# A change to a kernel

A Trainium2 kernel in raw Bass for eight cores. Each change is traced through the code before it is run; then its result is given, and at the end why.

## The inputs

From the reference program:

~~~python
kernel_name = 'mk_seq_preln_d1_jaxref_1024_325dd4'
def setup_inputs(seed: int = 0):
    np.random.seed(seed)
    _w = jnp.asarray
    def _L0_attn_setup():
        import jax, jax.numpy as jnp
        import numpy as np
        DIM = 1024
        HEADS = 16
        GROUPS = 4
        DIM_HEAD = 64
        INNER = HEADS * DIM_HEAD
        KV_DIM = 2 * DIM_HEAD * GROUPS
        B, N = (4, 2048)
        EPS = 1e-06
        def _layernorm(x, scale, bias, eps=EPS):
            mu = jnp.mean(x, axis=-1, keepdims=True)
            var = jnp.mean(jnp.square(x - mu), axis=-1, keepdims=True)
            return (x - mu) * jax.lax.rsqrt(var + eps) * scale + bias
        key = jax.random.key(seed)
        ks = jax.random.split(key, 10)
        lecun = lambda k, shape: jax.random.normal(k, shape, jnp.float32) * (1.0 / np.sqrt(shape[0]))
        return {'x': jax.random.normal(ks[0], (B, N, DIM), jnp.float32), 'ln_scale': jnp.ones((DIM,), jnp.float32), 'ln_bias': jnp.zeros((DIM,), jnp.float32), 'Wq': lecun(ks[1], (DIM, INNER)), 'Wkv': lecun(ks[2], (DIM, KV_DIM)), 'qn_scale': jnp.ones((DIM_HEAD,), jnp.float32), 'qn_bias': jnp.zeros((DIM_HEAD,), jnp.float32), 'kn_scale': jnp.ones((DIM_HEAD,), jnp.float32), 'kn_bias': jnp.zeros((DIM_HEAD,), jnp.float32), 'Wout': lecun(ks[3], (INNER, DIM))}
    _L0_attn_in = _L0_attn_setup()
    def _L0_ffn_setup():
        import jax, jax.numpy as jnp
        import numpy as np
        EMBED_DIM = 1024
        HIDDEN = 4 * EMBED_DIM
        BATCH, SEQ = (4, 4096)
        EPS = 1e-05
        def _quant_weight(w):
            s = jnp.clip(jnp.mean(jnp.abs(w)), EPS, None)
            wq = jnp.clip(jnp.round(w / s), -1.0, 1.0) * s
            return w + jax.lax.stop_gradient(wq - w)
        def _quant_act(x):
            scale = 127.0 / jnp.clip(jnp.max(jnp.abs(x), axis=-1, keepdims=True), EPS, None)
            xq = jnp.clip(jnp.round(x * scale), -128.0, 127.0) / scale
            return x + jax.lax.stop_gradient(xq - x)
        def _bitlinear(x, w):
            return jnp.einsum('bsi,oi->bso', _quant_act(x), _quant_weight(w))
        key = jax.random.key(seed)
        k1, k2, k3 = jax.random.split(key, 3)
        x = jax.random.normal(k1, (BATCH, SEQ, EMBED_DIM), dtype=jnp.float32)
        w1 = jax.random.normal(k2, (HIDDEN, EMBED_DIM), dtype=jnp.float32) * (1.0 / np.sqrt(EMBED_DIM))
        w2 = jax.random.normal(k3, (EMBED_DIM, HIDDEN), dtype=jnp.float32) * (1.0 / np.sqrt(HIDDEN))
        return {'x': x, 'w1': w1, 'w2': w2}
    _L0_ffn_in = _L0_ffn_setup()
    _d = {
        "L0_attn_x": _L0_attn_in["x"],
        "L0_attn_ln_scale": _L0_attn_in["ln_scale"],
        "L0_attn_ln_bias": _L0_attn_in["ln_bias"],
        "L0_attn_Wq": _L0_attn_in["Wq"],
        "L0_attn_Wkv": _L0_attn_in["Wkv"],
        "L0_attn_qn_scale": _L0_attn_in["qn_scale"],
        "L0_attn_qn_bias": _L0_attn_in["qn_bias"],
        "L0_attn_kn_scale": _L0_attn_in["kn_scale"],
        "L0_attn_kn_bias": _L0_attn_in["kn_bias"],
        "L0_attn_Wout": _L0_attn_in["Wout"],
        "L0_ffn_w1": _L0_ffn_in["w1"],
        "L0_ffn_w2": _L0_ffn_in["w2"],
    }
    _x0 = _d["L0_attn_x"]
    _d["L0_attn_x"] = jax.random.normal(jax.random.fold_in(jax.random.key(seed), 1), (16, 2048, 1024), dtype=_x0.dtype)
    del _x0
    return _d
~~~

## The kernel

This version passes the check below. Parts that the changes do not touch are left out, as marked.

~~~python
import numpy as np
import ml_dtypes
from contextlib import ExitStack
import concourse.bass as bass
import concourse.mybir as mybir
from concourse.bass_utils import run_bass_kernel_spmd
from concourse.alu_op_type import AluOpType as OP
F32 = mybir.dt.float32
BF16 = mybir.dt.bfloat16
F16 = mybir.dt.float16
F8 = mybir.dt.float8e4
AF = mybir.ActivationFunctionType
AX = mybir.AxisListType
NSEQ, N, D, NH, NG, DH, HID = 2, 2048, 1024, 16, 4, 64, 4096
NT = NSEQ * N // 128
# ... lines 16 to 23 stand in the diff
        self.order = {e: [] for e in ("pe", "act", "dve", "pool", "sp")}
        self.count = {}
        self.value = {}
        self.bank = {}
        self.due = []
        self.now = 0
    def put(self, engine, kind, *ix):
        name = kind + (str(ix[-1] % SLOTS[kind]) if kind in SLOTS else "")
        self.count[name] = self.count.get(name, 0) + 1
        self.value[(kind, *ix)] = (name, self.count[name] * (16 if kind in DMA else 1))
        self.order[engine].append((kind, *ix))
        if kind in PE_JOBS:
            self.bank[(kind, *ix)] = len(self.bank)
    def at(self, delay, engine, kind, *ix):
        self.due.append((self.now + delay, engine, kind, *ix))
# ... lines 39 to 49 left out
    def need(self, *job):
        if job not in self.value:
            self.flush(until=job)
        assert job in self.value, job
def make_plan():
    pl = Plan()
# ... lines 56 to 62 stand in the diff
        for T in range(4 * b, 4 * b + 4):
# ... lines 64 to 76 stand in the diff
            for t in range(T - 3, T + 1):
                put("dve", "KN", t)
# ... lines 79 to 81 left out
    def q(T, h):
# ... lines 83 to 86 left out
        if h == 1:
# ... lines 88 to 90 left out
            at(2, "dve", "QN", T)
    def qt(T):
# ... lines 93 to 104 stand in the diff
        put("dve", "WOE", T, h)
        if h == 1:
# ... lines 107 to 109 left out
    def yt(T):
# ... lines 111 to 125 left out
    def f2(T, h, k):
# ... lines 127 to 130 left out
        if k == 3:
            put("dve", "F2E", T, h)
# ... lines 133 to 139 stand in the diff
        return [(2.0, f2, T, h, k) for h in (0, 1) for k in range(4)]
    def HT(T):
        return [(0.6, ht, T, j) for j in range(4)]
    def Q(T):
        return [(2.0, q, T, h) for h in (0, 1)]
    def WO(T):
        return [(2.0, wo, T, h) for h in (0, 1)]
    def sg_user(i):
# ... lines 148 to 183 stand in the diff
        if b < 3:
            x_norm(b + 1)
            if b < 2:
# ... lines 187 to 207 stand in the diff
                jobs += [(0.0, x_norm, b)]
                if b < 7:
                    jobs += [(0.0, x_in, b + 1)]
# ... lines 211 to 254 stand in the diff
                i = 128 * p + 2 * k
# ... lines 256 to 272 stand in the diff
                spent += cost
                pos += 1
# ... lines 275 to 280 left out
        self.q, self.plan, self.sems, self.passed = q, plan, sems, {}
    def wait_ge(self, *job):
        name, value = self.plan.value[job]
        if self.passed.get(name, 0) < value:
            self.q.wait_ge(self.sems[name], value)
            self.passed[name] = value
def build_program(detect_races=True):
# ... lines 288 to 290 left out
    pl = make_plan()
    x_in = nc.dram_tensor("x", [NSEQ * N, D], F32, kind="ExternalInput").ap()
    wq_in = nc.dram_tensor("wq", [D, D], F32, kind="ExternalInput").ap()
    wkv_in = nc.dram_tensor("wkv", [D, 512], F32, kind="ExternalInput").ap()
    wout_in = nc.dram_tensor("wout", [D, D], F32, kind="ExternalInput").ap()
    w1t_in = nc.dram_tensor("w1t", [D, HID], F32, kind="ExternalInput").ap()
    w2t_in = nc.dram_tensor("w2t", [HID, D], F32, kind="ExternalInput").ap()
    ln2_in = nc.dram_tensor("ln2", [128, 16], F32, kind="ExternalInput").ap()
    qkn_in = nc.dram_tensor("qkn", [128, 4], F32, kind="ExternalInput").ap()
    qkr_in = nc.dram_tensor("qkr", [128, 256], F32, kind="ExternalInput").ap()
    idb_in = nc.dram_tensor("idb", [128, 128], BF16, kind="ExternalInput").ap()
    idh_in = nc.dram_tensor("idh", [128, 128], F16, kind="ExternalInput").ap()
# ... lines 303 to 316 stand in the diff
    V = sb("V", 2 * 4 * 16 * 65, BF16).rearrange("p (s g k d) -> p s g k d", s=2, g=4, k=16)
    QB = [sb(f"QB{i}", 4096, BF16) for i in range(2)]
# ... lines 319 to 327 stand in the diff
    YB = sb("YB", 1024, F32)
    YQ = YB.bitcast(F16)[:, 0:1024]
    YT = YB.bitcast(BF16)[:, 1024:2048].rearrange("p (c w) -> p c w", w=128)
# ... lines 331 to 342 stand in the diff
    idh = sb("c_idh", 128, F16)
# ... lines 344 to 356 stand in the diff
    bs3 = col("bs3", 12)
    mvx = col("mvx", 2 * NT)
# ... lines 359 to 365 stand in the diff
    ssq = col("ssq", 32)
    rq = col("rq", 32)
# ... lines 368 to 374 left out
    PS = es.enter_context(nc.psum_tensor("PS", [128, 2 * 1024], F32))[:].rearrange("p (k w) -> p k w", w=1024)
# ... lines 376 to 378 left out
    def bank(dt, *job):
        k = pl.bank[job] % 2
        return PA[:, 512 * k:512 * k + 512] if dt == F32 else \
            PA.bitcast(dt)[:, 1024 * k:1024 * k + 1024]
# ... lines 383 to 385 left out
    sems = {name: es.enter_context(nc.semaphore("m_" + name)) for name in pl.count}
# ... lines 387 to 390 left out
    def _(q):
        sp = Queue(q, pl, sems)
        for kind, *ix in pl.order["sp"]:
            if kind == "CONST":
                for dst, src in ((idb, idb_in), (idh, idh_in), (ones, ones_in), (ln2, ln2_in),
                                 (qkn, qkn_in), (qkr, qkr_in)):
# ... lines 397 to 438 stand in the diff
                q.dma_start(out=scr_x[b], in_=HT).then_inc(sems["SPL"], 16)
            elif kind == "LXT":
                b, = ix
                sp.wait_ge("SPL", b)
                if b == 1:
                    sp.wait_ge("KV", 31)
                else:
                    sp.wait_ge("S", 128 * (b - 1) - 1)
                q.dma_start(out=QB[b % 2], in_=scr_x[b]).then_inc(sems["LXT"], 16)
            elif kind == "WQS":
                sp.wait_ge("WQC", 3)
                q.dma_start(out=scr_wq, in_=WR).then_inc(sems["WQS"], 16)
            elif kind == "WOS":
                sp.wait_ge("WOC", 3)
                q.dma_start(out=scr_wo, in_=WOB).then_inc(sems["WOS"], 16)
            elif kind == "WRO":
# ... lines 455 to 465 stand in the diff
                sp.wait_ge("F2E", T, 1)
                q.dma_start(out=y_out[128 * T:128 * T + 128], in_=X2[:, T % 4]).then_inc(sems[f"OUT{T % 4}"], 16)
        for T in range(NT - 4, NT):
            sp.wait_ge("OUT", T)
    @blk.tensor
    def _(q):
        pe = Queue(q, pl, sems)
# ... lines 473 to 477 left out
        q.wait_ge(sems["CONST"], 96)
        for kind, *ix in pl.order["pe"]:
# ... lines 480 to 519 left out
                ins.then_inc(sems["XT"], 1)
# ... lines 521 to 531 left out
                ins.then_inc(sems["KV"], 1)
            elif kind == "KT":
# ... lines 534 to 537 left out
                for pr in (0, 1):
                    for t in range(4):
                        ins = q.transpose(out=o[:, 512 * pr + 128 * t:512 * pr + 128 * t + 128],
                                          in_=KH[:, t, 128 * pr:128 * pr + 128], identity=idb)
                ins.then_inc(sems["KT"], 1)
            elif kind == "Q":
                T, h = ix
                p, t = divmod(T, 4)
                free("Q", T, h)
                if p == 0:
# ... lines 548 to 557 stand in the diff
                                   rhs=WRc[:, c, 512 * h:512 * h + 512], start=(c == 0), stop=(c == 7))
                ins.then_inc(sems["Q"], 1)
            elif kind == "QT":
                T, = ix
                free("QT", T)
                pe.wait_ge("QN", T)
                o = bank(BF16, "QT", T)
                for c in range(8):
                    ins = q.transpose(out=o[:, 128 * c:128 * c + 128], in_=QH[:, T % 2, 128 * c:128 * c + 128],
                                      identity=idb)
                ins.then_inc(sems["QT"], 1)
# ... lines 569 to 588 stand in the diff
                T, = ix
                free("YT", T)
                pe.wait_ge("YQ", T)
                o = bank(F16, "YT", T)
                for c in range(8):
                    ins = q.transpose(out=o[:, 128 * c:128 * c + 128], in_=YQ[:, 128 * c:128 * c + 128],
                                      identity=idh)
                ins.then_inc(sems["YT"], 1)
# ... lines 597 to 605 left out
                ins.then_inc(sems["F1"], 1)
# ... lines 607 to 614 left out
                ins.then_inc(sems["HT"], 1)
            elif kind in ("F2", "F2+"):
                T, h, k = (*ix, 0) if kind == "F2" else ix
                if k == 0:
                    free("F2", T, h)
                    pe.wait_ge("HTE", T, 3)
                    pe.wait_ge("WT", 1, 15)
                o = bank(F32, "F2", T, h)
                for c in range(8 * k, 8 * k + 8):
                    ins = q.matmul(out=o, lhsT=HTc[:, c], rhs=W2[:, c, 512 * h:512 * h + 512],
                                   start=(c == 0), stop=(c == 31))
                if k == 3:
                    ins.then_inc(sems["F2"], 1)
            elif kind == "WS":
# ... lines 629 to 634 stand in the diff
    @blk.scalar
    def _(q):
        act = Queue(q, pl, sems)
        seq = [0]
        def then(ins):
            ins.then_inc(aseq, 1)
            seq[0] += 1
            q.wait_ge(aseq, seq[0])
        for kind, *ix in pl.order["act"]:
# ... lines 644 to 662 left out
            elif kind == "RX":
                b, = ix
                act.wait_ge("BN", 4 * b + 3)
                v = mvx[:, 8 * b:8 * b + 8].rearrange("p (t k) -> p t k", k=2)[:, :, 1]
# ... lines 667 to 672 stand in the diff
                act.wait_ge("KV", T)
                if T >= 4:
                    act.wait_ge("KN", T - 4)
                act.wait_ge("ONES", 0)
# ... lines 677 to 679 left out
                q.activation(out=KR[:, T % 4], in_=o[:, 0:256], func=AF.Copy).then_inc(sems["KVE"], 1)
# ... lines 681 to 687 left out
            elif kind == "RQ":
# ... lines 689 to 691 left out
                then(q.activation(out=o, in_=ssq[:, 16 * (T % 2):16 * (T % 2) + 16], func=AF.Ln,
                                  bias=cst[:, 1:2], scale=1.0 / 64))
                q.activation(out=o, in_=o, func=AF.Exp, scale=-0.5).then_inc(sems["RQ"], 1)
            elif kind == "R3":
# ... lines 696 to 698 left out
                then(q.activation(out=o, in_=mv3[:, 2 * T + 1:2 * T + 2], func=AF.Ln, bias=cst[:, 2:3]))
                q.activation(out=o, in_=o, func=AF.Exp, scale=-0.5).then_inc(sems["R3"], 1)
# ... lines 701 to 713 stand in the diff
        pool = Queue(q, pl, sems)
        for kind, *ix in pl.order["pool"]:
            if kind == "ONES":
                q.memset(wsum, 0.0)
# ... lines 718 to 730 stand in the diff
                if T >= 1:
                    pool.wait_ge("QRD", T - 1)
                q.tensor_tensor(out=XQ, in0=XS[:, T % 2], in1=XS[:, T % 2],
                                op=OP.mult).then_inc(sems["QSQ"], 1)
    @blk.vector
    def _(q):
        dve = Queue(q, pl, sems)
        seq = [0]
        def then(ins):
            ins.then_inc(vseq, 1)
            seq[0] += 1
            q.wait_ge(vseq, seq[0])
        q.wait_ge(sems["CONST"], 96)
        for kind, *ix in pl.order["dve"]:
            if kind == "NRM":
                u, = ix
# ... lines 747 to 753 stand in the diff
                dn = den[:, 8 * (u % 2):8 * (u % 2) + 8].rearrange("p (r t) -> p r t", t=4)
                then(q.reciprocal(out=dn, in_=acc[:, :, :, 64]))
                for r in (0, 1):
                    ins = q.tensor_tensor(out=AO[:, :, 128 * c + 64 * r:128 * c + 64 * r + 64],
                                          in0=acc[:, r, :, 0:64],
                                          in1=dn[:, r].unsqueeze(2).broadcast_to([128, 4, 64]), op=OP.mult)
                ins.then_inc(sems["NRM"], 1)
# ... lines 761 to 772 left out
            elif kind == "BNE":
# ... lines 774 to 777 left out
                then(q.scalar_tensor_tensor(out=gsum[:, 0:1], in0=gsum[:, 0:1], scalar=8.0, in1=gsum[:, 3:4],
                                            op0=OP.mult, op1=OP.add))
                q.tensor_scalar(out=nbnd, in0=gsum[:, 0:1], scalar1=-0.125 * 1.02, scalar2=-0.5,
# ... lines 781 to 792 stand in the diff
                b, t = divmod(T, 4)
                dve.wait_ge("RX", b)
# ... lines 795 to 801 stand in the diff
                dve.wait_ge("XT", b, j)
                if j == 0 and b >= 2:
                    dve.wait_ge("SPL", b - 1)
                    dve.wait_ge("KV", 4 * b - 1)
                o = bank(BF16, "XT", b, j)
                xn = QBc[0] if b == 0 else HTx
                for k in (0, 1):
                    c = 2 * j + k
# ... lines 810 to 815 stand in the diff
                k = T // 4 % 2 * 16 + T % 4 * 4
                q.tensor_reduce(out=ssk[:, k:k + 4], in_=KS[:, T % 2].rearrange("p (g d) -> p g d", d=64),
                                axis=AX.X, op=OP.add).then_inc(sems["KRD"], 1)
# ... lines 819 to 832 left out
            elif kind == "KTE":
# ... lines 834 to 836 left out
                q.tensor_scalar(out=K[:, s, :, 512 * k:512 * k + 512],
                                in0=bank(BF16, "KT", b).rearrange("p (g n) -> p g n", g=2),
                                scalar1=qkn[:, 2:3], scalar2=qkn[:, 3:4], op0=OP.mult,
                                op1=OP.add).then_inc(sems["KTE"], 1)
            elif kind == "QE":
                T, h = ix
# ... lines 843 to 850 stand in the diff
                T, = ix
                dve.wait_ge("QSQ", T)
                q.tensor_reduce(out=ssq[:, 16 * (T % 2):16 * (T % 2) + 16],
                                in_=XQ.rearrange("p (g d) -> p g d", d=64),
                                axis=AX.X, op=OP.add).then_inc(sems["QRD"], 1)
# ... lines 856 to 865 left out
                                op=OP.mult).then_inc(sems["QN"], 1)
            elif kind == "QTE":
# ... lines 868 to 870 left out
                if p == 0 and t == 0:
                    dve.wait_ge("KV", 3)
                q.tensor_scalar(out=QBc[p % 2][:, :, 128 * t:128 * t + 128],
                                in0=bank(BF16, "QT", T).rearrange("p (c w) -> p c w", w=128),
                                scalar1=qkn[:, 0:1], scalar2=qkn[:, 1:2], op0=OP.mult,
                                op1=OP.add).then_inc(sems["QTE"], 1)
# ... lines 877 to 891 stand in the diff
                T, = ix
# ... lines 893 to 932 left out
                q.tensor_scalar(out=H[:, 512 * n:512 * n + 512], in0=bank(F32, "F1", T, n), scalar1=c1[:, T:T + 1],
                                scalar2=None, op0=OP.mult).then_inc(sems["F1E"], 1)
# ... lines 935 to 950 left out
                                op1=OP.add).then_inc(sems["HQ"], 1)
# ... lines 952 to 958 left out
                q.tensor_scalar(out=HT[:, 1024 * j:1024 * j + 1024], in0=bank(F16, "HT", T, j), scalar1=-RND,
                                scalar2=None, op0=OP.add).then_inc(sems["HTE"], 1)
            elif kind == "F2E":
                T, h = ix
                dve.wait_ge("F2", T, h)
                dve.wait_ge("HQ", T)
                q.scalar_tensor_tensor(out=X2[:, T % 4, 512 * h:512 * h + 512], in0=bank(F32, "F2", T, h),
                                       scalar=c2[:, T:T + 1], in1=X2[:, T % 4, 512 * h:512 * h + 512],
                                       op0=OP.mult, op1=OP.add).then_inc(sems["F2E"], 1)
            elif kind == "WKC":
                i, = ix
# ... lines 970 to 976 stand in the diff
                                          axis=AX.X, op=OP.add)
                then(ins)
                then(q.tensor_scalar(out=wmean, in0=wmean, scalar1=1.0 / 64, scalar2=None, op0=OP.mult))
                for c in range(4):
                    q.tensor_tensor(out=WKV[:, 4 * i + c, 0:256].rearrange("p (g d) -> p g d", d=64),
                                    in0=w[:, c, 0:256].rearrange("p (g d) -> p g d", d=64),
# ... lines 983 to 999 stand in the diff
                r = wred[:, 16 * m:16 * m + 16]
                then(q.tensor_reduce(out=r[:, 0:1], in_=bank(F32, "WS", m)[:, 0:16], axis=AX.X, op=OP.add))
                then(q.tensor_scalar(out=r[:, 1:2], in0=r[:, 0:1], scalar1=1.0 / (D * HID), scalar2=1e-5,
                                     op0=OP.mult, op1=OP.max))
                q.tensor_scalar(out=r[:, 2:3], in0=r[:, 1:2], scalar1=1.0 / 127, scalar2=None, op0=OP.mult)
# ... lines 1005 to 1017 stand in the diff
                                     op0=OP.is_lt, saturate=False))
                q.scalar_tensor_tensor(out=dst, in0=src, scalar=wred[:, 16 * m + 3:16 * m + 4], in1=dst,
                                       op0=OP.is_gt, op1=OP.subtract, saturate=False).then_inc(sems["WT"], 1)
# ... lines 1021 to 1039 left out
        ln2=np.ascontiguousarray(np.concatenate(
            [np.asarray(L["L0_attn_ln_scale"], np.float32).reshape(8, 128).T,
             np.asarray(L["L0_attn_ln_bias"], np.float32).reshape(8, 128).T], axis=1)),
        qkn=np.ascontiguousarray(np.stack([np.tile(a, 2) for a in norms], axis=1)),
        qkr=np.ascontiguousarray(np.tile(np.concatenate(norms)[None], (128, 1))),
# ... lines 1045 to 1062 left out
~~~

## The check

Each version is built for the chip and then run in the instruction-level simulator with its race detector on. The run must end, and the outputs must be finite and agree with the reference within bounds. A version can fail by a data race, a semaphore race, a deadlock, NaN or inf, wrong values, a read of memory that it has not written, or a refusal by the build. The simulator fills memory that was never written with NaN and refuses most reads of bytes that still belong to an earlier tile.

## Change 1, to the kernel above

~~~diff
--- before.py
+++ after.py
@@ -16,8 +16,8 @@
 NB = NSEQ * N // 512
 RND = 1536.0
 TABLES = "natural_log_exp_and_others"
-SLOTS = {"SG": 2, "LX": 4, "OUT": 4}
-DMA = ("CONST", "SG", "LX", "OUT", "SPL", "LXT", "WRO", "WRQ", "WQS", "WOS")
+SLOTS = {"SG": 6, "SH": 4, "LK": 8, "LX": 4, "LAO": 2, "OUT": 4}
+DMA = ("CONST", "SG", "SH", "LK", "LX", "LAO", "AOS", "OUT", "SPL", "LXT", "WRO", "WRQ", "WQS", "WOS")
 PE_JOBS = ("XT", "KV", "KT", "Q", "QT", "AT", "WO", "YT", "F1", "HT", "F2", "WS")
 class Plan:
     def __init__(self):
@@ -56,7 +56,7 @@
     put, at = pl.put, pl.at
     def x_in(b):
         for T in range(4 * b, 4 * b + 4):
-            put("sp", "LX", T)
+            put("sp", "LK", T)
             put("dve", "BN", T)
         put("act", "RX", b)
     def x_norm(b):
@@ -64,13 +64,13 @@
             put("dve", "XN", T)
     def xt(b, j):
         put("pe", "XT", b, j)
-        put("dve", "XTE", b, j)
+        put("act" if b < 4 else "dve", "XTE", b, j)
         if j == 3 and b > 0:
             put("sp", "SPL", b)
     def kv(T):
         put("pe", "KV", T)
         put("act", "KVE", T)
-        put("pool", "KSQ", T)
+        put("dve", "KSQ", T)
         put("dve", "KRD", T)
         if T % 4 == 3:
             put("act", "RK", T // 4)
@@ -93,12 +93,13 @@
         pl.need("QN", T)
         put("pe", "QT", T)
         put("dve", "QTE", T)
+    def lao(T):
+        put("sp", "LAO", T)
     def at_(T):
-        pl.need("NRM", 8 * (T // 4) + 7)
         put("pe", "AT", T)
         put("dve", "ATE", T)
     def wo(T, h):
-        pl.need("LX", 32 + T)
+        pl.need("LX", T)
         if T and h == 0:
             pl.need("YQ", T - 1)
         put("pe", "WO", T, h)
@@ -133,7 +134,7 @@
             if h == 1:
                 put("sp", "OUT", T)
                 if T + 4 < NT:
-                    at(1, "sp", "LX", 36 + T)
+                    at(1, "sp", "LX", T + 4)
     def F1(T):
         return [(2.0, f1, T, n) for n in range(8)]
     def F2(T):
@@ -148,36 +149,48 @@
         if i < 2:
             return ("dve", "WKC", i)
         if i < 6:
-            return ("dve", "WQC", i - 2)
+            return ("pool", "WQC", i - 2)
         if i < 10:
             return ("act", "WOC", i - 6)
-        m, r = divmod(i - 10, 32)
-        return ("act", "WA", m, r) if r < 16 else ("dve", "WT", m, r - 16)
+        if i < 42:
+            return ("act" if i % 2 else "dve", "WA" if i % 2 else "WD", (i - 10) // 16, (i - 10) % 16)
+        return ("dve", "WT", 0, i - 42)
     def weights(i):
-        job = sg_user(i)
-        put(*job)
-        if job[1] == "WQC" and job[2] == 3:
-            put("sp", "WQS", 0)
-        if job[1] == "WOC" and job[2] == 3:
-            put("sp", "WOS", 0)
-        if job[1] == "WA" and job[3] == 15:
-            put("pe", "WS", job[2])
-            put("dve", "WSE", job[2])
-        if i + 2 < 74:
-            put("sp", "SG", i + 2)
+        if i < 58:
+            job = sg_user(i)
+            if job[1] == "WQC":
+                put("dve", "WQM", job[2])
+            put(*job)
+            if job[1] == "WQC" and job[2] == 3:
+                put("sp", "WQS", 0)
+            if job[1] == "WOC" and job[2] == 3:
+                put("sp", "WOS", 0)
+            if i in (25, 41):
+                put("pe", "WS", job[2])
+                put("dve", "WSE", job[2])
+            if i + 6 < 58:
+                put("sp", "SG", i + 6)
+            if i >= 54:
+                put("sp", "SH", i - 54)
+        else:
+            r = i - 58
+            put("dve", "WT", 1, r)
+            if r + 4 < 16:
+                put("sp", "SH", r + 4)
     put("sp", "CONST", 0)
-    put("sp", "SG", 0)
-    put("sp", "SG", 1)
     put("pool", "ONES", 0)
     put("dve", "BND", 0)
     put("act", "BNA", 0)
     put("dve", "BNE", 0)
     x_in(0)
+    put("sp", "SG", 0)
+    put("sp", "SG", 1)
     weights(0)
     weights(1)
     x_norm(0)
     x_in(1)
-    weights(2)
+    for i in range(2, 6):
+        put("sp", "SG", i)
     for b in range(4):
         for j in range(4):
             xt(b, j)
@@ -187,21 +200,22 @@
                 x_in(b + 2)
         for T in range(4 * b, 4 * b + 4):
             kv(T)
-        weights(3 + 2 * b)
+        weights(2 + b)
         kt(b)
-        if b < 3:
-            weights(4 + 2 * b)
     for T in range(4):
         for h in (0, 1):
             q(T, h)
         if T > 1:
             qt(T - 2)
+        weights(6 + T)
+        weights(10 + 2 * T)
+        weights(11 + 2 * T)
     qt(2)
     qt(3)
     x_in(4)
-    stream = 10
+    stream = 18
     tail = []
-    for p in range(NB + 1):
+    for p in range(NB + 2):
         jobs = []
         if p == 0:
             for b in range(4, 8):
@@ -211,44 +225,46 @@
                 jobs += [(0.6, xt, b, j) for j in range(4)]
                 jobs += [(2.0, kv, T) for T in range(4 * b, 4 * b + 4)]
                 jobs += [(0.6, kt, b)]
+        A = 4 * (p + 1)
+        if p < 2:
+            jobs += [(0.0, put, "sp", "LXT", p + 1)]
+            jobs += Q(A) + Q(A + 1) + Q(A + 2) + [(0.6, qt, A)] + Q(A + 3) + [(0.6, qt, A + t) for t in (1, 2, 3)]
+            if p == 1:
+                jobs += [(0.0, put, "sp", "WRO", 2), (0.0, lao, 0), (0.0, lao, 1)]
+                jobs += [(0.0, put, "sp", "LX", t) for t in range(4)]
         else:
-            T = 4 * (p - 1)
-            jobs += tail[:4] + [(0.6, at_, T)] + WO(T) + [(0.6, at_, T + t) for t in (1, 2, 3)]
-            jobs += [(0.6, yt, T)] + WO(T + 1) + F1(T) + tail[4:]
-            jobs += [(0.6, yt, T + 1)] + WO(T + 2) + F1(T + 1) + HT(T) + F2(T)
+            T = 4 * (p - 2)
+            jobs += tail[:4] + [(0.6, at_, T), (0.0, lao, T + 2)] + WO(T) + [(0.6, at_, T + 1), (0.0, lao, T + 3)]
+            jobs += [(0.6, yt, T)] + WO(T + 1) + F1(T) + tail[4:] + [(0.6, at_, T + 2)]
+            jobs += [(0.6, yt, T + 1)] + WO(T + 2) + F1(T + 1) + HT(T) + F2(T) + [(0.6, at_, T + 3)]
             jobs += [(0.6, yt, T + 2)] + WO(T + 3)
             if p < NB - 1:
-                jobs += [(0.0, put, "sp", "WRQ", p + 1), (0.0, put, "sp", "LXT", p + 1)]
+                jobs += [(0.0, put, "sp", "WRQ", p), (0.0, put, "sp", "LXT", p + 1)]
             jobs += F1(T + 2) + HT(T + 1) + F2(T + 1) + [(0.6, yt, T + 3)]
             if p < NB - 1:
-                A = T + 8
                 jobs += Q(A) + Q(A + 1) + Q(A + 2) + [(0.6, qt, A)] + Q(A + 3) + [(0.6, qt, A + 1)]
                 jobs += [(0.0, put, "sp", "WRO", p + 1)]
             jobs += F1(T + 3) + HT(T + 2) + F2(T + 2)
             if p < NB - 1:
                 jobs += [(0.6, qt, A + 2), (0.6, qt, A + 3)]
+            if p <= NB:
+                jobs += [(0.0, lao, T + 4), (0.0, lao, T + 5)]
             jobs += HT(T + 3)
             tail = F2(T + 3)
-            if p == NB:
+            if p == NB + 1:
                 jobs += tail
-        if p == 0:
-            jobs += [(0.0, put, "sp", "LXT", 1)]
-            jobs += Q(4) + Q(5) + Q(6) + [(0.6, qt, 4)] + Q(7) + [(0.6, qt, t) for t in (5, 6, 7)]
-            jobs += [(0.0, put, "sp", "WRO", 1)]
-            jobs += [(0.0, put, "sp", "LX", 32 + t) for t in range(4)]
         total = sum(j[0] for j in jobs)
         pos, spent, granted = 0, 0.0, 0.0
         bonus = 5.0
-        base = (total - (4 * bonus if 0 < p < NB else 0)) / 64
+        base = (total - (4 * bonus if 1 < p < NB else 0)) / 64
         for k in range(64):
             pl.now += 1
             gelu = any(d[2] == "GEL" and d[0] <= pl.now for d in pl.due)
             pl.flush()
-            if p == 0:
-                if stream < 74:
-                    weights(stream)
-                    stream += 1
-            granted += base + (bonus if gelu and p < NB else 0.0)
+            if p < 2 and k % 2 == 0 and stream < 74:
+                weights(stream)
+                stream += 1
+            granted += base + (bonus if gelu and 1 < p < NB else 0.0)
             mid = (spent + granted) / 2
             last = k == 63
             if p < NB:
@@ -256,17 +272,19 @@
                 for kt2 in (i, i + 1):
                     put("pe", "S", kt2)
                     put("act", "EXP", kt2)
-            while pos < len(jobs) and spent + jobs[pos][0] / 2 < mid and not (k == 0 and jobs[pos][1] == at_):
+            while pos < len(jobs) and spent + jobs[pos][0] / 2 < mid:
                 cost, fn, *args = jobs[pos]
                 fn(*args)
                 spent += cost
                 pos += 1
-            if p < NB or k == 0:
+            if p < NB or (p == NB and k == 0):
                 for kt2 in (128 * p + 2 * k - 2, 128 * p + 2 * k - 1):
                     if kt2 >= 0:
                         put("pe", "PV", kt2)
                         if kt2 % 16 == 15:
                             put("dve", "NRM", kt2 // 16)
+                        if kt2 % 128 == 127:
+                            put("sp", "AOS", kt2 // 128)
             while pos < len(jobs) and (last or spent + jobs[pos][0] / 2 < granted):
                 cost, fn, *args = jobs[pos]
                 fn(*args)
@@ -303,14 +321,16 @@
     ones_in = nc.dram_tensor("ones", [128, 128], F32, kind="ExternalInput").ap()
     y_out = nc.dram_tensor("y", [NSEQ * N, D], F32, kind="ExternalOutput").ap()
     scr_x = nc.dram_tensor("scr_x", [NB, 128, 4096], BF16).ap()
+    scr_ao = nc.dram_tensor("scr_ao", [NB, 128, 4096], BF16).ap()
     scr_wq = nc.dram_tensor("scr_wq", [128, 8192], BF16).ap()
     scr_wo = nc.dram_tensor("scr_wo", [128, 8192], BF16).ap()
     def sb(name, width, dt):
         return es.enter_context(nc.sbuf_tensor(name, [128, width], dt))[:]
-    W1 = sb("W1", 8 * HID, F8).rearrange("p (c w) -> p c w", w=HID)
+    W1f = sb("W1", 8 * HID, F8)
+    W1 = W1f.rearrange("p (c w) -> p c w", w=HID)
+    WOB = W1f.bitcast(BF16)[:, 8192:16384]
     W2f = sb("W2", 32 * D, F8)
     W2 = W2f.rearrange("p (c w) -> p c w", w=D)
-    WOB = W2f.bitcast(BF16)[:, 0:8192]
     WR = sb("WR", 8192, BF16)
     WRc = WR.rearrange("p (c w) -> p c w", w=D)
     K = sb("K", 2 * 2 * N, BF16).rearrange("p (s g n) -> p s g n", s=2, g=2)
@@ -319,9 +339,12 @@
     QBc = [a.rearrange("p (c w) -> p c w", w=512) for a in QB]
     WKV = QBc[1]
     P = sb("P", 4 * 1024, BF16).rearrange("p (k w) -> p k w", w=1024)
-    AO = sb("AO", 4 * 1024, BF16).rearrange("p (t w) -> p t w", w=1024)
+    AOf = sb("AO", 4 * 1024, BF16)
+    AO = AOf.rearrange("p (t w) -> p t w", w=1024)
     XS = sb("XS", 2 * 1024, F32).rearrange("p (k w) -> p k w", w=1024)
-    AOT = XS.rearrange("p k w -> p (k w)").bitcast(BF16).rearrange("p (t c w) -> p t c w", t=4, c=8)
+    XSb = XS.rearrange("p k w -> p (k w)").bitcast(BF16)
+    AOL = XSb[:, 0:2048].rearrange("p (k w) -> p k w", w=1024)
+    AOT = XSb[:, 2048:4096].rearrange("p (k c w) -> p k c w", k=2, c=8)
     XQ = sb("XQ", 1024, F32)
     X2 = sb("X2", 4 * 1024, F32).rearrange("p (k w) -> p k w", w=1024)
     XC = sb("XC", 1024, F32)
@@ -331,12 +354,15 @@
     KR = YB.rearrange("p (k w) -> p k w", w=256)
     KS = XC.rearrange("p (k w) -> p k w", w=256)
     H = sb("H", HID, F32)
-    SG = H.rearrange("p (k w) -> p k w", w=2048)
     HQ = sb("HQ", HID, F16)
     XN = HQ.bitcast(BF16).rearrange("p (t w) -> p t w", w=1024)
     HT = sb("HT", HID, BF16)
     HTc = HT.rearrange("p (c w) -> p c w", w=128)
     HTx = HT.rearrange("p (c w) -> p c w", w=512)
+    SG = [W2f.bitcast(F32)[:, 2048 * k:2048 * k + 2048] for k in range(4)] + \
+        [H[:, 2048 * k:2048 * k + 2048] for k in range(2)]
+    SH = [SG[4], SG[5], HQ.bitcast(F32), HT.bitcast(F32)]
+    XK = [X2[:, k] for k in range(4)] + [W1f.bitcast(F32)[:, 1024 * k:1024 * k + 1024] for k in range(4)]
     QH = sb("QH", 2 * 1024, BF16).rearrange("p (k w) -> p k w", w=1024)
     KH = QH[:, 0].rearrange("p (t w) -> p t w", w=256)
     idb = sb("c_idb", 128, BF16)
@@ -344,13 +370,13 @@
     ones = sb("c_ones", 128, F32)
     ln2 = sb("c_ln2", 16, F32)
     qkn = sb("c_qkn", 4, F32)
-    qkr = sb("c_qkr", 256, F32)
+    qkr = AOf.bitcast(F32)[:, 0:256]
     cols = {}
     def col(name, width):
         cols[name] = sb("s_" + name, width, F32)
         return cols[name]
     cst = col("cst", 3)
-    gtmp = col("gtmp", 256)
+    gtmp = AOf.bitcast(F32)[:, 256:512]
     gsum = col("gsum", 8)
     nbnd = col("nbnd", 1)
     bst = col("bst", 24).rearrange("p (k w) -> p k w", w=12)
@@ -359,7 +385,7 @@
     rx = col("rx", NT)
     wsum = col("wsum", 32)
     wmean = col("wmean", 16)
-    gmean = col("gmean", 32)
+    gmean = col("gmean", 128)
     wred = col("wred", 32)
     ssk = col("ssk", 32)
     rk = col("rk", 32)
@@ -397,42 +423,69 @@
                     q.dma_start(out=dst, in_=src).then_inc(sems["CONST"], 16)
             elif kind == "SG":
                 i, = ix
-                slot = SG[:, i % 2]
+                slot = SG[i % 6]
+                if 6 <= i < 8:
+                    sp.wait_ge("WKC", i - 6)
+                elif 8 <= i < 12:
+                    sp.wait_ge("WQC", i - 8)
+                elif 12 <= i < 16:
+                    sp.wait_ge("WOC", i - 12)
+                elif 16 <= i < 48:
+                    sp.wait_ge("WA" if i % 2 else "WD", (i - 16) // 16, (i - 16) % 16)
+                elif i >= 48:
+                    sp.wait_ge("WT", 0, i - 48)
                 if i < 2:
                     q.dma_start(out=slot.rearrange("p (c w) -> p c w", w=512),
                                 in_=wkv_in[512 * i:512 * i + 512].rearrange("(c p) w -> p c w", p=128)
-                                ).then_inc(sems[f"SG{i % 2}"], 16)
-                    continue
-                if i < 4:
-                    sp.wait_ge("WKC", i - 2)
-                elif i < 8:
-                    sp.wait_ge("WQC", i - 4)
-                elif i < 12:
-                    sp.wait_ge("WOC", i - 8)
-                elif (i - 12) % 32 < 16:
-                    sp.wait_ge("WA", (i - 12) // 32, (i - 12) % 32)
-                else:
-                    sp.wait_ge("WT", (i - 12) // 32, (i - 12) % 32 - 16)
-                if i < 10:
-                    w_in, r = (wq_in, i - 2) if i < 6 else (wout_in, i - 6)
-                else:
-                    w_in, r = (w1t_in, (i - 10) % 16) if i < 42 else (w2t_in, (i - 42) % 16)
-                if 10 <= i < 42:
-                    q.dma_start(out=slot, in_=w_in[128 * (r // 2):128 * (r // 2) + 128,
-                                                   2048 * (r % 2):2048 * (r % 2) + 2048]
-                                ).then_inc(sems[f"SG{i % 2}"], 16)
-                else:
+                                ).then_inc(sems[f"SG{i % 6}"], 16)
+                elif i < 10 or 26 <= i < 42:
+                    w_in, r = (wq_in, i - 2) if i < 6 else (wout_in, i - 6) if i < 10 else (w2t_in, i - 26)
                     q.dma_start(out=slot.rearrange("p (c w) -> p c w", w=1024),
                                 in_=w_in[256 * r:256 * r + 256].rearrange("(c p) w -> p c w", p=128)
-                                ).then_inc(sems[f"SG{i % 2}"], 16)
+                                ).then_inc(sems[f"SG{i % 6}"], 16)
+                else:
+                    r = (i - 10) % 16
+                    q.dma_start(out=slot, in_=w1t_in[128 * (r // 2):128 * (r // 2) + 128,
+                                                     2048 * (r % 2):2048 * (r % 2) + 2048]
+                                ).then_inc(sems[f"SG{i % 6}"], 16)
+            elif kind == "SH":
+                r, = ix
+                if r >= 4:
+                    sp.wait_ge("WT", 1, r - 4)
+                elif r < 2:
+                    sp.wait_ge("WT", 0, (10, 11)[r])
+                elif r == 2:
+                    sp.wait_ge("XT", 7, 3)
+                else:
+                    sp.wait_ge("SPL", 7)
+                    sp.wait_ge("KV", 31)
+                q.dma_start(out=SH[r % 4].rearrange("p (c w) -> p c w", w=1024),
+                            in_=w2t_in[256 * r:256 * r + 256].rearrange("(c p) w -> p c w", p=128)
+                            ).then_inc(sems[f"SH{r % 4}"], 16)
+            elif kind == "LK":
+                T, = ix
+                if T >= 8:
+                    sp.wait_ge("XN", T - 8)
+                q.dma_start(out=XK[T % 8], in_=x_in[128 * T:128 * T + 128]).then_inc(sems[f"LK{T % 8}"], 16)
             elif kind == "LX":
-                j, = ix
-                if j >= 36:
-                    sp.wait_ge("OUT", j - 36)
-                elif j >= 4:
-                    sp.wait_ge("XN", j - 4)
-                T = j % 32
-                q.dma_start(out=X2[:, j % 4], in_=x_in[128 * T:128 * T + 128]).then_inc(sems[f"LX{j % 4}"], 16)
+                T, = ix
+                if T >= 4:
+                    sp.wait_ge("OUT", T - 4)
+                else:
+                    sp.wait_ge("XN", 31)
+                q.dma_start(out=X2[:, T % 4], in_=x_in[128 * T:128 * T + 128]).then_inc(sems[f"LX{T % 4}"], 16)
+            elif kind == "AOS":
+                p, = ix
+                sp.wait_ge("NRM", 8 * p + 7)
+                q.dma_start(out=scr_ao[p], in_=AOf).then_inc(sems["AOS"], 16)
+            elif kind == "LAO":
+                T, = ix
+                sp.wait_ge("AOS", T // 4)
+                sp.wait_ge("QN", min(4 * (T // 4) + 11, NT - 1))
+                if T >= 2:
+                    sp.wait_ge("AT", T - 2)
+                q.dma_start(out=AOL[:, T % 2], in_=scr_ao[T // 4, :, 1024 * (T % 4):1024 * (T % 4) + 1024]
+                            ).then_inc(sems[f"LAO{T % 2}"], 16)
             elif kind == "SPL":
                 b, = ix
                 sp.wait_ge("XTE", b, 3)
@@ -455,11 +508,11 @@
                 p, = ix
                 sp.wait_ge("WOS", 0)
                 sp.wait_ge("WQS", 0)
-                sp.wait_ge("Q", min(4 * p + 3, NT - 1), 1)
+                sp.wait_ge("Q", 4 * p + 3, 1)
                 q.dma_start(out=WR, in_=scr_wo).then_inc(sems["WRO"], 16)
             elif kind == "WRQ":
                 p, = ix
-                sp.wait_ge("WO", 4 * (p - 1) - 1, 1)
+                sp.wait_ge("WO", 4 * p - 5, 1)
                 q.dma_start(out=WR, in_=scr_wq).then_inc(sems["WRQ"], 16)
             elif kind == "OUT":
                 T, = ix
@@ -548,10 +601,10 @@
                     pe.wait_ge("XTE", 0, 3)
                 else:
                     pe.wait_ge("LXT", p)
-                if p < 2:
+                if p < 3:
                     pe.wait_ge("WQC", 3)
                 else:
-                    pe.wait_ge("WRQ", p)
+                    pe.wait_ge("WRQ", p - 1)
                 o = bank(F32, "Q", T, h)
                 for c in range(8):
                     ins = q.matmul(out=o, lhsT=QBc[p % 2][:, c, 128 * t:128 * t + 128],
@@ -569,20 +622,20 @@
             elif kind == "AT":
                 T, = ix
                 free("AT", T)
-                pe.wait_ge("NRM", 8 * (T // 4) + 7)
+                pe.wait_ge("LAO", T)
                 o = bank(BF16, "AT", T)
                 for c in range(8):
-                    ins = q.transpose(out=o[:, 128 * c:128 * c + 128], in_=AO[:, T % 4, 128 * c:128 * c + 128],
+                    ins = q.transpose(out=o[:, 128 * c:128 * c + 128], in_=AOL[:, T % 2, 128 * c:128 * c + 128],
                                       identity=idb)
                 ins.then_inc(sems["AT"], 1)
             elif kind == "WO":
                 T, h = ix
                 free("WO", T, h)
                 pe.wait_ge("ATE", T)
-                pe.wait_ge("WRO", min(T // 4 + 1, NB - 1))
+                pe.wait_ge("WRO", min(T // 4 + 2, NB - 1))
                 o = bank(F32, "WO", T, h)
                 for c in range(8):
-                    ins = q.matmul(out=o, lhsT=AOT[:, T % 4, c], rhs=WRc[:, c, 512 * h:512 * h + 512],
+                    ins = q.matmul(out=o, lhsT=AOT[:, T % 2, c], rhs=WRc[:, c, 512 * h:512 * h + 512],
                                    start=(c == 0), stop=(c == 7))
                 ins.then_inc(sems["WO"], 1)
             elif kind == "YT":
@@ -629,6 +682,7 @@
                 m, = ix
                 free("WS", m)
                 pe.wait_ge("WA", m, 15)
+                pe.wait_ge("WD", m, 14)
                 o = bank(F32, "WS", m)
                 q.matmul(out=o[:, 0:16], lhsT=ones, rhs=wsum[:, 16 * m:16 * m + 16],
                          start=True, stop=True).then_inc(sems["WS"], 1)
@@ -667,6 +721,19 @@
                 o = rx[:, 4 * b:4 * b + 4]
                 then(q.activation(out=o, in_=v, func=AF.Ln, bias=cst[:, 0:1], scale=float(1.0 + 1e-6)))
                 q.activation(out=o, in_=o, func=AF.Exp, scale=-0.5).then_inc(sems["RX"], 1)
+            elif kind == "XTE":
+                b, j = ix
+                act.wait_ge("XT", b, j)
+                if j == 0 and b >= 2:
+                    act.wait_ge("SPL", b - 1)
+                    act.wait_ge("KV", 4 * b - 1)
+                o = bank(BF16, "XT", b, j)
+                xn = QBc[0] if b == 0 else HTx
+                for k in (0, 1):
+                    c = 2 * j + k
+                    ins = q.activation(out=xn[:, c], in_=o[:, 512 * k:512 * k + 512], func=AF.Identity,
+                                       bias=ln2[:, 8 + c:9 + c], scale=ln2[:, c:c + 1])
+                ins.then_inc(sems["XTE"], 1)
             elif kind == "KVE":
                 T, = ix
                 s, kt = divmod(T, 16)
@@ -701,13 +768,14 @@
             elif kind == "WOC":
                 i, = ix
                 act.wait_ge("SG", 6 + i)
-                q.activation(out=WOB[:, 2048 * i:2048 * i + 2048], in_=SG[:, i % 2],
+                q.activation(out=WOB[:, 2048 * i:2048 * i + 2048], in_=SG[i],
                              func=AF.Copy).then_inc(sems["WOC"], 1)
             elif kind == "WA":
                 m, r = ix
-                act.wait_ge("SG", 10 + 32 * m + r)
+                act.wait_ge("SG", 10 + 16 * m + r)
                 act.wait_ge("ONES", 0)
-                q.activation(out=SG[:, r % 2], in_=SG[:, r % 2], func=AF.Abs,
+                w = SG[(10 + 16 * m + r) % 6]
+                q.activation(out=w, in_=w, func=AF.Abs,
                              accum_out=wsum[:, 16 * m + r:16 * m + r + 1]).then_inc(sems["WA"], 1)
     @blk.gpsimd
     def _(q):
@@ -718,13 +786,13 @@
                 for k, v in enumerate((1e-11, 1e-6, 1e-5)):
                     q.memset(cst[:, k:k + 1], v)
                 q.memset(V.rearrange("p s g k d -> p (s g k) d")[:, :, 64:65], 1.0).then_inc(sems["ONES"], 1)
-            elif kind == "KSQ":
-                T, = ix
-                pool.wait_ge("KVE", T)
-                if T >= 2:
-                    pool.wait_ge("KRD", T - 2)
-                q.tensor_tensor(out=KS[:, T % 2], in0=KR[:, T % 4], in1=KR[:, T % 4],
-                                op=OP.mult).then_inc(sems["KSQ"], 1)
+            elif kind == "WQC":
+                i, = ix
+                pool.wait_ge("WQM", i)
+                q.tensor_tensor(out=WR[:, 2048 * i:2048 * i + 2048].rearrange("p (g d) -> p g d", d=64),
+                                in0=SG[2 + i].rearrange("p (g d) -> p g d", d=64),
+                                in1=gmean[:, 32 * i:32 * i + 32].unsqueeze(2).broadcast_to([128, 32, 64]),
+                                op=OP.subtract).then_inc(sems["WQC"], 1)
             elif kind == "QSQ":
                 T, = ix
                 pool.wait_ge("QE", T, 1)
@@ -747,7 +815,7 @@
                 p, c = divmod(u, 8)
                 dve.wait_ge("PV", 16 * u + 15)
                 if c == 0 and p:
-                    dve.wait_ge("AT", 4 * p - 1)
+                    dve.wait_ge("AOS", p - 1)
                 if u >= 2:
                     dve.wait_ge("NRM", u - 2)
                 acc = PVr[:, :, 0:260].rearrange("p r (t d) -> p r t d", d=65)
@@ -781,12 +849,12 @@
                                 op0=OP.mult, op1=OP.add).then_inc(sems["BNE"], 1)
             elif kind == "BN":
                 T, = ix
-                dve.wait_ge("LX", T)
+                dve.wait_ge("LK", T)
                 if T >= 2:
                     dve.wait_ge("BN", T - 2)
                 st = bst[:, T % 2]
-                q.bn_stats(out=st[:, 0:6], in_=X2[:, T % 4, 0:512])
-                then(q.bn_stats(out=st[:, 6:12], in_=X2[:, T % 4, 512:1024]))
+                q.bn_stats(out=st[:, 0:6], in_=XK[T % 8][:, 0:512])
+                then(q.bn_stats(out=st[:, 6:12], in_=XK[T % 8][:, 512:1024]))
                 q.bn_aggr(out=mvx[:, 2 * T:2 * T + 2], in_=st).then_inc(sems["BN"], 1)
             elif kind == "XN":
                 T, = ix
@@ -795,7 +863,7 @@
                 dve.wait_ge("BN", T)
                 if b:
                     dve.wait_ge("XT", b - 1, 3)
-                q.tensor_scalar(out=XN[:, t], in0=X2[:, T % 4], scalar1=mvx[:, 2 * T:2 * T + 1],
+                q.tensor_scalar(out=XN[:, t], in0=XK[T % 8], scalar1=mvx[:, 2 * T:2 * T + 1],
                                 scalar2=rx[:, T:T + 1], op0=OP.subtract, op1=OP.mult).then_inc(sems["XN"], 1)
             elif kind == "XTE":
                 b, j = ix
@@ -810,6 +878,13 @@
                     ins = q.tensor_scalar(out=xn[:, c], in0=o[:, 512 * k:512 * k + 512], scalar1=ln2[:, c:c + 1],
                                           scalar2=ln2[:, 8 + c:9 + c], op0=OP.mult, op1=OP.add)
                 ins.then_inc(sems["XTE"], 1)
+            elif kind == "KSQ":
+                T, = ix
+                dve.wait_ge("KVE", T)
+                if T >= 2:
+                    dve.wait_ge("KRD", T - 2)
+                q.tensor_tensor(out=KS[:, T % 2], in0=KR[:, T % 4], in1=KR[:, T % 4],
+                                op=OP.mult).then_inc(sems["KSQ"], 1)
             elif kind == "KRD":
                 T, = ix
                 dve.wait_ge("KSQ", T)
@@ -843,8 +918,8 @@
                 dve.wait_ge("Q", T, h)
                 if T >= 2:
                     dve.wait_ge("QN", T - 2)
-                if T >= 8:
-                    dve.wait_ge("WO", 4 * (T // 4) - 5, 1)
+                if T >= 12:
+                    dve.wait_ge("WO", 4 * (T // 4) - 9, 1)
                 q.tensor_copy(out=XS[:, T % 2, 512 * h:512 * h + 512],
                               in_=bank(F32, "Q", T, h)).then_inc(sems["QE"], 1)
             elif kind == "QRD":
@@ -877,15 +952,15 @@
             elif kind == "ATE":
                 T, = ix
                 dve.wait_ge("AT", T)
-                dve.wait_ge("QN", min(4 * (T // 4) + 7, NT - 1))
-                if T >= 4:
-                    dve.wait_ge("WO", T - 4, 1)
-                q.tensor_copy(out=AOT[:, T % 4], in_=bank(BF16, "AT", T).rearrange("p (c w) -> p c w", w=128)
+                dve.wait_ge("QN", min(4 * (T // 4) + 11, NT - 1))
+                if T >= 2:
+                    dve.wait_ge("WO", T - 2, 1)
+                q.tensor_copy(out=AOT[:, T % 2], in_=bank(BF16, "AT", T).rearrange("p (c w) -> p c w", w=128)
                               ).then_inc(sems["ATE"], 1)
             elif kind == "WOE":
                 T, h = ix
                 dve.wait_ge("WO", T, h)
-                dve.wait_ge("LX", 32 + T)
+                dve.wait_ge("LX", T)
                 q.tensor_tensor(out=X2[:, T % 4, 512 * h:512 * h + 512], in0=bank(F32, "WO", T, h),
                                 in1=X2[:, T % 4, 512 * h:512 * h + 512], op=OP.add).then_inc(sems["WOE"], 1)
             elif kind == "BN3":
@@ -970,7 +1045,7 @@
                 dve.wait_ge("SG", i)
                 if i:
                     dve.wait_ge("WKC", i - 1)
-                w = SG[:, i % 2].rearrange("p (c w) -> p c w", w=512)
+                w = SG[i].rearrange("p (c w) -> p c w", w=512)
                 for c in range(4):
                     ins = q.tensor_reduce(out=wmean[:, 4 * c:4 * c + 4],
                                           in_=w[:, c, 0:256].rearrange("p (g d) -> p g d", d=64),
@@ -983,17 +1058,12 @@
                                     in1=wmean[:, 4 * c:4 * c + 4].unsqueeze(2).broadcast_to([128, 4, 64]),
                                     op=OP.subtract)
                 q.tensor_copy(out=WKV[:, 4 * i:4 * i + 4, 256:512], in_=w[:, :, 256:512]).then_inc(sems["WKC"], 1)
-            elif kind == "WQC":
+            elif kind == "WQM":
                 i, = ix
                 dve.wait_ge("SG", 2 + i)
-                if i:
-                    dve.wait_ge("WQC", i - 1)
-                w = SG[:, i % 2].rearrange("p (g d) -> p g d", d=64)
-                then(q.tensor_reduce(out=gmean, in_=w, axis=AX.X, op=OP.add))
-                then(q.tensor_scalar(out=gmean, in0=gmean, scalar1=1.0 / 64, scalar2=None, op0=OP.mult))
-                q.tensor_tensor(out=WR[:, 2048 * i:2048 * i + 2048].rearrange("p (g d) -> p g d", d=64), in0=w,
-                                in1=gmean.unsqueeze(2).broadcast_to([128, 32, 64]),
-                                op=OP.subtract).then_inc(sems["WQC"], 1)
+                m = gmean[:, 32 * i:32 * i + 32]
+                then(q.tensor_reduce(out=m, in_=SG[2 + i].rearrange("p (g d) -> p g d", d=64), axis=AX.X, op=OP.add))
+                q.tensor_scalar(out=m, in0=m, scalar1=1.0 / 64, scalar2=None, op0=OP.mult).then_inc(sems["WQM"], 1)
             elif kind == "WSE":
                 m, = ix
                 dve.wait_ge("WS", m)
@@ -1005,13 +1075,24 @@
                 q.tensor_scalar(out=r[:, 3:4], in0=r[:, 1:2], scalar1=0.5, scalar2=None, op0=OP.mult)
                 q.tensor_scalar(out=r[:, 4:5], in0=r[:, 1:2], scalar1=-0.5, scalar2=None,
                                 op0=OP.mult).then_inc(sems["WSE"], 1)
+            elif kind == "WD":
+                m, r = ix
+                dve.wait_ge("SG", 10 + 16 * m + r)
+                dve.wait_ge("ONES", 0)
+                q.tensor_reduce(out=wsum[:, 16 * m + r:16 * m + r + 1], in_=SG[(10 + 16 * m + r) % 6], axis=AX.X,
+                                op=OP.add, apply_absolute_value=True).then_inc(sems["WD"], 1)
             elif kind == "WT":
                 m, r = ix
-                dve.wait_ge("SG", 26 + 32 * m + r)
                 dve.wait_ge("WSE", m)
-                if m == 1:
+                if m == 0:
+                    dve.wait_ge("SG", 42 + r)
                     dve.wait_ge("WOS", 0)
-                src = SG[:, r % 2]
+                    dve.wait_ge("XN", 31)
+                    src = SG[r % 6]
+                else:
+                    dve.wait_ge("SH", r)
+                    dve.wait_ge("WT", 0, 15)
+                    src = SH[r % 4]
                 dst = W1[:, r // 2, 2048 * (r % 2):2048 * (r % 2) + 2048] if m == 0 else \
                     W2f[:, 2048 * r:2048 * r + 2048]
                 then(q.tensor_scalar(out=dst, in0=src, scalar1=wred[:, 16 * m + 4:16 * m + 5], scalar2=None,
~~~

### Trace

1. Hunks in order.
- `SLOTS`/`DMA`: `SG` goes to 6 semaphores; `SH` 4, `LK` 8, `LAO` 2 and `AOS` are new.
- Plan: `x_in` loads through `LK`; `XTE` of b<4 goes to ACT; `KSQ` goes to DVE; `lao` is added; `LX` is renumbered.
- `sg_user`/`weights`: lookahead 2 becomes 6, `WD` splits the abs sums, `WQC` goes to Pool behind a DVE `WQM`, and W2's second pass uses `SH`.
- Prologue: the order of the `weights(...)` calls changes. Main loop: `NB + 2` passes, AO spilled through `scr_ao`.
- Buffers: `WOB` and `XK[4..7]` in W1, `SG[0..3]` in W2, `SG[4..5]` in H, `SH` over H/HQ/HT, `qkr`/`gtmp` in AO, `AOL`/`AOT` in XS, `gmean` 128 wide.
- Engine code: sp branches for `SG`, `SH`, `LK`, `LX`, `AOS`, `LAO`; the matching waits on PE, ACT, Pool and DVE.

2. Aliases in bytes per partition. W1f holds 8*4096 = 32768 bytes. `XK[4..7]` takes 4*4096 = 16384 bytes from 0, and `WOB` takes bf16 8192..16383, bytes 16384..32767, so the two are disjoint. W2f is also 32768 bytes, and `SG[0..3]` fill it exactly (4*8192). H is 16384 bytes, two slots. HQ and HT are 8192 bytes each, one `SH` slot each. `qkr` and `gtmp` lose their own storage while `gmean` gains 384 bytes, so SBUF use falls.

3. Do WT writes destroy live aliases? `WT` with m=0 waits `WOS` (WOB read out) and `XN` 31 (last XK read). With m=1 it waits `WT` 0,15, after which no SG slot in W2f is read. `XN` 31 must precede `WT` 0,0 on DVE. `WT` 0,0 is i=42, at p=0 and k=2*(42-18)=48. The p=0 jobs cost about 11 units per b, granted about 0.975 per step, so `x_norm(7)` comes near k=34. That closes.

4. `SH` slots. r=0 and r=1 wait `WT` 0,10 and 0,11, the last m=0 users of slots 4 and 5 (10%6=4, 11%6=5). r=2 waits `XT` 7,3, the last reader of XN in HQ. r=3 waits `SPL` 7 and `KV` 31, the readers of HT. `weights(54)` queues `SH` 0 after `WT` 0,12, so no cycle arises there.

5. `XTE` is incremented by ACT for b<4 and by DVE afterwards. Could the increments overlap? DVE's first, b=4 j=0, waits `SPL` 3, and `SPL` 3 on sp waits `XTE` 3,3. All ACT increments come earlier, so this closes. ACT may take PSUM input with [128,1] scale and bias.

6. `WQC` on Pool reads SG (SBUF) and `gmean` and writes WR, all SBUF, which is legal for an engine with no PSUM access. It waits `WQM` i, whose last op writes the same `gmean` slice.

7. `LK`: T>=8 waits `XN` T-8, the last reader of `XK[T % 8]`; `BN` waits `LK` T. LK8 waits XN 0, and `x_norm(0)` is queued long before. This closes.

8. SG wait formulas against the slot's previous user, i-6. i=6,7: `WKC` i-6. i=8..11: `WQC` i-8. i=12..15: `WOC` i-12. i=16..47: `WA` or `WD` at index i-16, the user of i-6 with the same parity. i>=48: `WT` 0,i-48. Each formula names the right job.

9. The formulas are right only if sp reaches SG i before its consumer is needed by a later sp wait. `weights(i)` puts the consumer of SG i, then `put("sp", "SG", i + 6)`. In sequential order SG i is always queued at `weights(i-6)`, earlier. Prologue order: SG 0, 1, then 6 and 7 from `weights(0)` and `weights(1)`, then 2..5. SG 6 and 7 wait `WKC` 0 and 1, which need only SG 0 and 1. Good. Then `weights(2)` to `weights(5)` queue SG 8..11.

10. The next loop is not sequential: for T in 0..3, `weights(6 + T)`, `weights(10 + 2 * T)`, `weights(11 + 2 * T)`. Is each consumer's load queued in time?
- T=0: `weights(6)` queues SG 12. `weights(10)` consumes SG 10 (queued) and queues SG 16. `weights(11)` consumes SG 11 and queues SG 17.
- T=1: `weights(7)` queues SG 13. `weights(12)` consumes 12 and queues 18. `weights(13)` consumes 13, just queued, and queues 19.
- T=2: `weights(8)` queues SG 14. `weights(14)` consumes 14 and queues 20. `weights(15)` consumes SG 15, which only `weights(9)` queues, at T=3. It also queues SG 21.
- T=3: `weights(9)` queues SG 15, after SG 21 on the sp queue.

11. Does that inversion block? `sg_user(15)` gives `("act", "WA", 0, 5)`. SG 21 on sp has 16 <= 21 < 48 and odd i, so it runs `sp.wait_ge("WA", 0, 5)`. WA puts so far are (0,1), (0,3), (0,5), so the wait is WA >= 3. Earlier sp waits on WA reached only 1 (SG 17) and 2 (SG 19), so `passed` does not elide it.
On ACT, WA(0,5) runs `act.wait_ge("SG", 15)`. Semaphore SG3 is assigned in put order: SG 3 → 16, SG 9 → 32, SG 21 → 48, SG 15 → 64. ACT therefore waits for SG3 >= 64.

12. Can anything else raise these counts? SG3 is incremented only by sp DMAs of slot 3. When sp stands at SG 21 it has issued SG 3 and SG 9, so SG3 stops at 32. The DMAs 21 and 15 both lie at or behind the blocked wait on the same in-order sp stream. WA gets its third increment only from WA(0,5) itself, and no other job increments WA. Each engine has its own instruction stream and meets the others only through semaphores, per the architecture page of the Trainium skill, so nothing breaks the cycle: sp waits for WA(0,5), and ACT waits for SG 15 behind sp.

13. Could `Plan` reorder this? `put` appends directly to `order`; only `at` defers, and `weights` uses none of it. `need` is not called for SG, so no plan assertion stops it either. The cycle holds on every schedule.

14. Remaining places. `LAO` T waits `AOS` T//4, and `NRM` of the next pass waits `AOS` p-1 before rewriting AO. AOT has two slots, guarded by `WO` T-2. `WRO` numbering p=2..NB-1 agrees with `min(T // 4 + 2, NB - 1)`. The BND lines that read `qkr` are left out; NRM, the next writer of AO, comes far later on DVE. None of these gives an earlier failure.

15. Weighing: the aliases and semaphore sharing checked are ordered by waits. The queue inversion of SG 21 before SG 15 is certain and stalls the run during the first four Q tiles. Forecast: the kernel hangs, with sp and ACT waiting on each other.

Verdict before the run: it deadlocks (chance of passing: 2 in 100).

### Result

The version deadlocked.

~~~text
DeadlockException: Deadlock detected!
simulate(): machine quiescent with 5 timeline(s) still parked — deadlock:
  Core 0: SP waits for ACT, ACT waits for SP.
  Core 0: SP is stuck at I-117 (EventSemaphore, just before kernel.py:448): m_WA (Sem142) is 2 and must be >= 3. ACT I-20423 (Activation, kernel.py:778) would add 1, but comes 1 instruction after I-20422, where ACT is stuck; 13 more instructions would add to it.
  Core 0: ACT is stuck at I-20422 (EventSemaphore, just before kernel.py:778): m_SG3 (Sem120) is 32 and must be >= 64. SP I-118 (DMACopy, kernel.py:448) would add 16, but comes 1 instruction after I-117, where SP is stuck; 7 more instructions would add to it.
  Core 0: PE is stuck at I-944 (EventSemaphore, just before kernel.py:619): m_QE (Sem138) is 6 and must be >= 7. DVE I-24427 (TensorCopy, kernel.py:923) would add 1, but comes 4 instructions after I-24423, where DVE is stuck; 57 more instructions would add to it.
  Core 0: PL is stuck at I-24018 (EventSemaphore, just before kernel.py:801): m_QE (Sem138) is 6 and must be >= 8. DVE I-24427 (TensorCopy, kernel.py:923) would add 1, but comes 4 instructions after I-24423, where DVE is stuck; 57 more instructions would add to it.
  Core 0: DVE is stuck at I-24423 (EventSemaphore, just before kernel.py:938): m_RQ (Sem144) is 1 and must be >= 2. ACT I-20427 (Activation, kernel.py:761) would add 1, but comes 5 instructions after I-20422, where ACT is stuck; 30 more instructions would add to it.
~~~

## Trying a fix

Steps 10 to 12 found it: SP before SG 21 has m_WA 2, needs 3; ACT before WA(0,5) has m_SG3 32, needs 64, because SG 15 queues behind SG 21. PE, PL and DVE wait downstream. The repair keeps the `weights(i)` calls ascending, so loads stay ordered.

~~~diff
--- before.py
+++ after.py
@@ -208,7 +208,7 @@
         if T > 1:
             qt(T - 2)
-        weights(6 + T)
-        weights(10 + 2 * T)
-        weights(11 + 2 * T)
+        weights(6 + 3 * T)
+        weights(7 + 3 * T)
+        weights(8 + 3 * T)
     qt(2)
     qt(3)
~~~

The four rounds now call `weights` 6 to 17 once each, and `stream = 18` continues. SG 12 to 23 enter the sp queue in order, each behind the user it waits for, and the slot counts match. WOC 3 and WOS come earlier, without touching `XK`. The remaining risk is a fault hidden later: `SH` over H, HQ and HT, or the spilled AO, whose left-out neighbours cannot be checked. The printed waits there point to earlier jobs. Chance of passing: 77 in 100.

The patched version deadlocked.

~~~text
DeadlockException: Deadlock detected!
simulate(): machine quiescent with 5 timeline(s) still parked — deadlock:
  Core 0: DVE waits for PE, PE waits for DVE.
  Core 0: DVE is stuck at I-25027 (EventSemaphore, just before kernel.py:938): m_QT (Sem147) is 8 and must be >= 9. PE I-3839 (Matmult, kernel.py:619) would add 1, but comes 48 instructions after I-3791, where PE is stuck; 23 more instructions would add to it.
  Core 0: PE is stuck at I-3791 (EventSemaphore, just before kernel.py:559): m_NRM (Sem152) is 12 and must be >= 13. DVE I-25038 (TensorTensor, kernel.py:825) would add 1, but comes 11 instructions after I-25027, where DVE is stuck; 51 more instructions would add to it.
[cut]
~~~

### A second try, on top of the first

The SG fault is gone; another that it hid now shows. DVE has m_QT 8 and needs 9, which is QT 8; the wait, likely in a left-out QN line, belongs to QN 10 reusing `QH`. PE has m_NRM 12 and needs 13, which is NRM 12, later on DVE; the message is cut after this pair. Change 1 gives pass 1 only 18.4 units, 0.29 per step. `qt(8)` follows Q(10), and after its second half needs about 1.3 more units, over four steps, but QN 10 is due in two. PE meets NRM 12's wait before QT 8, and DVE meets QN 10 before NRM 12. Each QT T must be planned before Q(T + 2) ends; QN 11 has the same slip with QT 9. Reordering the jobs holds at any pace, unlike a new delay.

~~~diff
--- before.py
+++ after.py
@@ -229,5 +229,6 @@
         if p < 2:
             jobs += [(0.0, put, "sp", "LXT", p + 1)]
-            jobs += Q(A) + Q(A + 1) + Q(A + 2) + [(0.6, qt, A)] + Q(A + 3) + [(0.6, qt, A + t) for t in (1, 2, 3)]
+            jobs += Q(A) + Q(A + 1) + [(0.6, qt, A)] + Q(A + 2) + [(0.6, qt, A + 1)] + Q(A + 3)
+            jobs += [(0.6, qt, A + 2), (0.6, qt, A + 3)]
             if p == 1:
                 jobs += [(0.0, put, "sp", "WRO", 2), (0.0, lao, 0), (0.0, lao, 1)]
~~~

In passes 0 and 1, QT A and A+1 now precede the Q jobs that schedule QN A+2 and A+3, so DVE never waits for a later QT. QN A and A+1 are due before their own QT, and costs are unchanged. QTE overwrites only columns that Q of its own tile already read. From pass 2 on, the base is about 2.45 units per step, so the old order fits. Faults in the AO spill or the `SH` aliases may still show. Chance of passing: 74 in 100.

The patched version passed the check.

The run confirms that both hunks together pass, and the two deadlocks show that each was needed; the patched version was not run on a chip. It cures both cycles and undoes nothing of the change. That QN waits for QT was a guess at left-out lines. "must be planned before Q(T + 2) ends" is too strong: before QN T + 2 suffices. The base "about 2.45" fails for pass 2: 2.2. From pass 2 on the order still leans on the pace.

## Why change 1 failed

Two rules decide the case. The first comes from the code: a load on the in-order sp stream must not stand behind a wait whose increment needs that load. Before the change the `weights` calls ran in ascending order, which kept every load ahead of its consumer.

`WOS` 0, which `weights(9)` puts on sp right before `SG` 15, closes a second cycle in the same order: it runs `sp.wait_ge("WOC", 3)`, and `weights(9)` puts `WOC` 3 on ACT behind `WA` (0,5). The ascending calls cure it too.

The second rule comes from the second run: a job deferred by a fixed number of steps must not fall so far ahead of a job it waits for on another engine that this engine first meets a wait for work queued behind the deferred job. A paced list that slows down can bring this about. Before the change Q(8) to Q(11) shared pass 1 with a full list of other jobs, so `qt` followed closely.

A chip would hang too: the architecture page of the Trainium skill gives each engine its own instruction stream, synchronized only through semaphores, and the waits sit in the program.

The trace in hindsight. Steps 10 to 12 decided it, and the first run printed the values that they derive. The trace did not note the second cycle through `WOC` 3, which leaves its finding intact. It also did not compare the two-step delay of QN with the slower pace of pass 1, so step 14's remaining places miss the fault that the second run showed. Step 14's remark on the BND lines rests on left-out code; the patched version passed with it.

To carry over. When a change deepens a load lookahead and interleaves its consumers out of index order, list the puts on the loading queue in program order. Check that each consumer's load stands ahead of every wait on that consumer, and that no earlier job on the consumer's engine needs a later one. Where some jobs are deferred by a fixed delay and others are paced by cost, recompute the pace of each pass and repeat the check.
